# A change to a kernel

A Trainium2 kernel in raw Bass. Each change is traced through the code before it is run; then its result is given, and at the end why.

## The inputs

From the reference program:

~~~python
kernel_name = 'mk_flamingo_gated_d2_seqx_r8_7550d1'
~~~

The reference program's inputs, by name, type and shape:

~~~text
x: float32 [32, 100, 256]
ctx_512: float32 [32, 1444, 64]
g_xattn: float32 [2]
g_ffn: float32 [2]
L0_xattn_Wq: float32 [256, 256]
L0_xattn_Wkv_expand: float32 [512, 64]
L0_xattn_Wout: float32 [256, 256]
L0_ffn_router_w: float32 [8, 256]
L0_ffn_w_gate: float32 [8, 176, 256]
L0_ffn_w_up: float32 [8, 176, 256]
L0_ffn_w_down: float32 [8, 256, 176]
L1_xattn_Wq: float32 [2048, 256]
L1_xattn_w_kc_q: float32 [16, 128, 192]
L1_xattn_w_kc_kv: float32 [16, 128, 64]
L1_xattn_W_qr: float32 [16, 192, 64]
L1_xattn_W_kr: float32 [16, 64, 64]
L1_xattn_Wo: float32 [256, 2048]
L1_ffn_w1: float32 [1024, 256]
L1_ffn_b1: float32 [1024]
L1_ffn_gamma: float32 [1024]
L1_ffn_beta: float32 [1024]
L1_ffn_w2: float32 [256, 1024]
L1_ffn_b2: float32 [256]
~~~

## The kernel

This version passes the check below. Parts that the changes do not touch are left out, as marked.

~~~python
from contextlib import ExitStack
import concourse.bass as bass
from concourse import mybir
F32 = mybir.dt.float32
F32R = mybir.dt.float32r
BF16 = mybir.dt.bfloat16
U32 = mybir.dt.uint32
ALU = mybir.AluOpType
ACT = mybir.ActivationFunctionType
AX = mybir.AxisListType
B, S, D = 32, 100, 256
LK, DL = 1444, 64
G = 4
NG = B // G
T = G * S
KT = D // 128
H = 16
HD = D // H
E, I = 8, 176
# ... lines 20 to 22 left out
HALF = CQ // 2
NT = 12
KP = 121
CH = 2
CQS = H * S // CH
QT = [128] * 6 + [32]
F = 1024
EPS = 1e-5
PRIMED = 1
ROUND = 12582912.0
def keys_of(r):
    return KP if r < 4 else KP - 1
# ... lines 35 to 65 left out
        sb = lambda n, s, d=F32: ctx.enter_context(nc.sbuf_tensor(n, s, d))
        ps = lambda n, s, d=F32: ctx.enter_context(nc.psum_tensor(n, s, d))
        def count(name):
            counters.append(sem(name))
            return counters[-1]
# ... lines 71 to 95 left out
        s_ps = ps("a_s_ps", [128, 4, 512])
        p_ps = ps("a_p_ps", [128, 2, 512])
        o_ps = ps("a_o_ps", [128, 512])
# ... lines 99 to 104 left out
        s_ready, max_ready, diff_ready = count("a_s_ready"), count("a_max_ready"), count("a_diff_ready")
        prob_ready, pt_ready, pt_copied, pv_done = count("a_prob_ready"), count("a_pt_ready"), count("a_pt_copied"), count("a_pv_done")
        rden_ready, cn_ready, ct_ready, ct_copied = count("a_rden_ready"), count("a_cn_ready"), count("a_ct_ready"), count("a_ct_copied")
        f_ready, x_added = count("a_f_ready"), count("a_x_added")
# ... lines 109 to 212 left out
                    def add_x(b):
                        v.wait_ge(f_ready, PRIMED + it * G + b + 1)
                        v.scalar_tensor_tensor(xg(b), f_ps[0:S, 0:D], m.tg[0:S, 0:1], xg(b), ALU.mult, ALU.add).then_inc(x_added, 1)
# ... lines 216 to 391 left out
def phase_moe(nc, outer, sem, io, m):
    counters = []
    with ExitStack() as ctx:
        sb = lambda n, s, d=F32: ctx.enter_context(nc.sbuf_tensor(n, s, d))
        ps = lambda n, s, d=F32: ctx.enter_context(nc.psum_tensor(n, s, d))
        def count(name):
            counters.append(sem(name))
            return counters[-1]
# ... lines 400 to 432 left out
        x_added = count("b_x_added")
# ... lines 434 to 436 left out
        with nc.Block() as block:
# ... lines 438 to 603 left out
            def _(pe):
                parts = ((0, 0), (0, 1), (1, 0))
                def turn_rows(it):
                    pe.wait_ge(xn_ready, PRIMED + (it + 1) * G)
                    for k in range(KT):
                        for j in range(G):
                            mm = pe.transpose(gu_ps[:, 1, k, j * S:(j + 1) * S], xn[:, j, k * 128:(k + 1) * 128], m.ident[0:S, 0:S])
                        mm.then_inc(xt_ps_ready, 1)
# ... lines 612 to 674 left out
def phase_l1_weights(nc, outer, sem, io, m):
    with ExitStack() as ctx:
        sb = lambda n, s, d=F32: ctx.enter_context(nc.sbuf_tensor(n, s, d))
        ps = lambda n, s, d=F32: ctx.enter_context(nc.psum_tensor(n, s, d))
# ... lines 679 to 686 left out
        with nc.Block() as block:
# ... lines 688 to 728 left out
            def _(a):
                for h in range(H):
                    a.wait_ge(m_mm, h + 1)
                    src = b_ps[0:HALF, h % 2, 0:2 * DL].rearrange("p (i d) -> p i d", i=2)
                    a.activation(m.mqk[:, :, h, :], src, ACT.Copy).then_inc(m_out, 1)
                for hh in range(H // 2):
                    a.wait_ge(c_mm, hh + 1)
                    a.activation(m.cvo[:, hh, :], b_ps[:, 2 + hh % 2, 0:D], ACT.Copy).then_inc(c_out, 1)
# ... lines 737 to 743 stand in the diff
    with ExitStack() as ctx:
        counters = []
        sb = lambda n, s, d=F32: ctx.enter_context(nc.sbuf_tensor(n, s, d))
        ps = lambda n, s, d=F32: ctx.enter_context(nc.psum_tensor(n, s, d))
        def count(name):
            counters.append(sem(name))
            return counters[-1]
        qcos, qsin = sb("c_qcos", [HALF, 2, S]), sb("c_qsin", [HALF, 2, S])
        kcos, ksin = sb("c_kcos", [KP, NT, DL]), sb("c_ksin", [KP, NT, DL])
# ... lines 753 to 755 left out
        rc, rs, rot = sb("c_rc", [HALF, 2, T]), sb("c_rs", [HALF, 2, T]), sb("c_rot", [HALF, 4, 2, T])
        q1 = sb("c_q1", [128, G, CH * CQS], F32R)
        q2 = sb("c_q2", [65, G, CH * CQS], F32R)
        kv, kva = sb("c_kv", [KP, NT, DL]), sb("c_kva", [KP, NT, DL])
        val, ones = sb("c_val", [KP, 2, NT, DL]), sb("c_ones", [KP, 32])
# ... lines 761 to 774 stand in the diff
        xt_ps_ready, split_hi, xt_ready = count("c_xt_ps_ready"), count("c_split_hi"), count("c_xt_ready")
        wide_ready, roped, rot_ready = count("c_wide_ready"), count("c_roped"), count("c_rot_ready")
        q_ps_ready, q1_ready, q2_ready = count("c_q_ps_ready"), count("c_q1_ready"), count("c_q2_ready")
# ... lines 778 to 818 stand in the diff
        with nc.Block() as block:
            @block.sync
            def _(sp):
                for c in counters:
                    sp.sem_inc(c, PRIMED)
# ... lines 824 to 827 left out
                def load_keys(b):
                    src = io["ctx_512"][bass.ds(b, 1)].rearrange("b l d -> (b l) d")
                    main = src[0:NT * 120].rearrange("(p r) d -> p r d", r=NT)
                    sp.dma_start(kv[0:120], main).then_inc(kv_loaded, 16)
# ... lines 832 to 838 stand in the diff
                    sp.dma_start(io["den"].rearrange("(p f) -> p f", p=S), rden[:]).then_inc(rdb_row, 16)
                    sp.wait_ge(rdb_row, 16 * (ch + 1))
# ... lines 841 to 851 stand in the diff
                    sp.dma_start(io["spill"][bass.ds(b, 1)].rearrange("b s d -> (b s) d"), xr[:, j, :]).then_inc(x_stored, 16)
                    sp.wait_ge(x_stored, 16 * (b + 1))
                    sp.sem_inc(m.carrier, 1)
                    if more:
                        load_residual(b + G, j)
                def head(gi, prev):
# ... lines 858 to 883 stand in the diff
                sp.dma_start(kcos[:], io["kcos"]).then_inc(t_loaded, 16)
                sp.dma_start(ksin[:], io["ksin"]).then_inc(t_loaded, 16)
                load_keys(0)
# ... lines 887 to 890 left out
                load_keys(1)
                head(0, False)
                with sp.Fori(0, NG - 1) as it:
                    group(it, True)
                    head(it + 1, True)
# ... lines 896 to 902 stand in the diff
                for j in range(G):
                    sp.wait_ge(xr_loaded[j], 16 * NG)
                sp.sem_inc(m.carrier, 1)
                sp.wait_ge(x_stored, 16 * B)
                sp.sem_inc(m.carrier, 1)
            @block.gpsimd
            def _(g):
# ... lines 910 to 930 stand in the diff
                    g.wait_ge(k1_hi, PRIMED + (b + 1) * 3)
                    g.sem_inc(m.carrier, 1)
                    g.tensor_copy(k2[j % 2][0:DL, :], k1[j % 2][0:DL, :]).then_inc(k2_ready, 1)
                def head(gi):
                    for i in range(H):
                        n = gi * H + i
                        if i >= 4:
                            g.wait_ge(q_ps_ready, PRIMED + gi * (H // 2) + i // 2 - 1)
                        for a in range(2):
                            g.wait_ge(roped, PRIMED + 4 * n + 2 * (a + 1))
# ... lines 941 to 960 stand in the diff
                    group(it, True)
                    head(it + 1)
                group(NG - 1, False)
            @block.vector
            def _(v):
# ... lines 966 to 979 left out
                def split_keys(b, j):
                    for k in range(3):
                        cols = slice(k * 4 * KP, (k + 1) * 4 * KP)
                        v.wait_ge(k1_hi, PRIMED + b * 3 + k + 1)
                        v.tensor_tensor(k1[j % 2][DL:128, cols], m_ps[0:DL, k, 0:4 * KP], k1[j % 2][0:DL, cols].bitcast(F32),
                                        ALU.subtract).then_inc(k1_ready, 1)
                def reduce_max(ch, c, t):
                    n = QT[t]
                    v.wait_ge(maxs_ready, PRIMED + ch * NQT + t + 1)
                    v.tensor_reduce(mneg[0:n, c, t:t + 1], m_ps[0:n, :, 0:4 * KP], AX.XY, ALU.max, negate=True).then_inc(mneg_ready, 1)
                def invert(ch):
                    v.wait_ge(den_loaded, 64 * (ch + 1))
                    v.reciprocal(rden[:], den[:]).then_inc(rden_ready, 1)
                def normalise(ch, c):
                    v.wait_ge(rdb_loaded, 32 * (ch + 1))
                    v.tensor_tensor(ct[:, c, :], onum[:], rdb[:], ALU.mult).then_inc(ct_ready, 1)
                def add_x(b, j, n):
# ... lines 997 to 1010 stand in the diff
                        for a in range(2):
                            if i >= 1:
                                v.wait_ge(rot_ready, PRIMED + 2 * n - 1 + a)
                            for dst, tab, half in ((rc, qcos, a), (rs, qsin, 1 - a)):
                                v.tensor_tensor(dst[:, a, :].rearrange("p (b s) -> p b s", b=G),
                                                wide_bank(i, half)[0:HALF, 0:T].rearrange("p (b s) -> p b s", b=G),
# ... lines 1017 to 1054 stand in the diff
                    v.memset(k2[i][DL:DL + 1, :].bitcast(F32), 1.0).then_inc(consts, 1)
                v.memset(ones[:], 1.0).then_inc(consts, 1)
# ... lines 1057 to 1060 left out
                head(0, False)
                with v.Fori(0, NG - 1) as it:
# ... lines 1063 to 1068 stand in the diff
                v.wait_ge(x_added, PRIMED + B)
            @block.scalar
            def _(a):
                def copy_queries(gi, pair):
                    a.wait_ge(q_ps_ready, PRIMED + gi * (H // 2) + pair + 1)
                    a.sem_inc(m.carrier, 1)
# ... lines 1075 to 1081 stand in the diff
                        a.activation(k1[j % 2][0:DL, k * 4 * KP:(k + 1) * 4 * KP], m_ps[0:DL, k, 0:4 * KP], ACT.Copy).then_inc(k1_hi, 1)
                def drain(ch):
# ... lines 1084 to 1120 stand in the diff
                    pe.wait_ge(xn_ready, PRIMED + (n + 1) * G)
                    for k in range(KT):
                        for j in range(G):
                            mm = pe.transpose(m_ps[:, k, j * S:(j + 1) * S], xa[:, j, k * 128:(k + 1) * 128], m.ident[0:S, 0:S])
                        mm.then_inc(xt_ps_ready, 1)
                def turn_keys(b, j):
                    pe.wait_ge(kva_ready, PRIMED + (b + 1) * 2)
                    pe.sem_inc(m.carrier, 1)
                    for k in range(3):
                        for r in range(4 * k, 4 * k + 4):
                            mm = pe.transpose(m_ps[0:DL, k, (r - 4 * k) * KP:(r - 4 * k + 1) * KP], kva[:, r, :], m.ident[0:KP, 0:KP])
# ... lines 1132 to 1147 stand in the diff
                        mm = pe.matmul(m_ps[0:S, 2, 0:D], ct[:, hh // 4, (hh % 4) * S:(hh % 4 + 1) * S], m.cvo[:, hh, :], start=(hh == 0), stop=(hh == H // 2 - 1))
                    mm.then_inc(f_ready, 1)
                def head(gi, prev):
# ... lines 1151 to 1158 stand in the diff
                                    mm = pe.matmul(wide_bank(i, a)[0:HALF, 0:T], m.a[w][:, k, HEADS[i], a * HALF:(a + 1) * HALF], xt[x][:, k, :],
                                                   start=(q == 0 and k == 0), stop=(q == 2 and k == KT - 1))
                        mm.then_inc(wide_ready, 1)
                    def absorbed(pair):
                        n = gi * (H // 2) + pair
                        pe.wait_ge(rot_ready, PRIMED + 4 * (n + 1))
                        if pair >= 1:
# ... lines 1166 to 1251 stand in the diff
                with pe.Fori(0, NG - 1) as it:
# ... lines 1253 to 1258 stand in the diff
    P = 128
    NTL = B * S // P
    CK = 5
# ... lines 1262 to 1264 left out
    with ExitStack() as ctx:
        counters = []
        sb = lambda n, s, d=F32: ctx.enter_context(nc.sbuf_tensor(n, s, d))
        ps = lambda n, s, d=F32: ctx.enter_context(nc.psum_tensor(n, s, d))
        def count(name):
            counters.append(sem(name))
            return counters[-1]
        rows = sb("d_rows", [P, NTL, D])
# ... lines 1273 to 1275 left out
        ones = sb("d_ones", [128, 128])
# ... lines 1277 to 1308 left out
        y_ready, x_added, stored, res_ready = count("d_y_ready"), count("d_x_added"), sem("d_stored"), count("d_res_ready")
# ... lines 1310 to 1312 left out
        with nc.Block() as block:
# ... lines 1314 to 1366 left out
            def _(v):
# ... lines 1368 to 1372 left out
                def rows_ahead(c):
                    tiles = slice(c * CK, (c + 1) * CK)
# ... lines 1375 to 1518 left out
            def _(pe):
                def turn_rows(c):
                    pe.wait_ge(vec, PRIMED + (c + 1) * NX)
                    for k in range(KT):
                        if c * KT + k > 0:
                            pe.wait_ge(xt_ready, PRIMED + c * KT + k)
                        for j in range(CK):
                            mm = pe.transpose(t_ps[:, 0, j * P:(j + 1) * P], xq[:, j, k * 128:(k + 1) * 128], identb[:])
                        mm.then_inc(xt_ps_ready, 1)
# ... lines 1528 to 1564 left out
def build(nc, io):
    with ExitStack() as outer:
        sb = lambda n, s, d=F32: outer.enter_context(nc.sbuf_tensor(n, s, d))
        sem = lambda n: outer.enter_context(nc.semaphore(n))
# ... lines 1569 to 1572 left out
        m.carrier = sem("wait_carrier")
        io["spill"] = nc.dram_tensor("x_spill", (B, S, D), F32, kind="Internal").ap()
        io["den"] = nc.dram_tensor("l1_denominators", (CQS,), F32, kind="Internal").ap()
# ... lines 1576 to 1607 left out
    rows = np.zeros((40, E * I), np.float32)
    for e in range(E):
        rows[e] = rows[32 + e] = row_expert == e
# ... lines 1611 to 1623 left out
def kernel(**inputs):
# ... lines 1625 to 1647 left out
    for n, v in lay.items():
        arrays[f"in_{n}"] = v
        io[n] = nc.dram_tensor(f"in_{n}", v.shape, F32, kind="ExternalInput").ap()
    io["out"] = nc.dram_tensor("out_rows", (B, S, D), F32, kind="ExternalOutput").ap()
# ... lines 1652 to 1654 left out
~~~

## The check

Each version is built for the chip and then run in the instruction-level simulator with its race detector on. The run must end, and the outputs must be finite and agree with the reference within bounds. A version can fail by a data race, a semaphore race, a deadlock, NaN or inf, wrong values, a read of memory that it has not written, or a refusal by the build. The simulator fills memory that was never written with NaN and refuses most reads of bytes that still belong to an earlier tile.

## Change 1, to the kernel above

~~~diff
--- before.py
+++ after.py
@@ -737,7 +737,8 @@
 def phase_l1_attention(nc, outer, sem, io, m):
     NQT = len(QT)
     NU = G * CH * NT
-    LAG = 2
+    NP, CP, BP = NU // 2, NT // 2, CH * NT // 2
+    ACC = CP - 1
     CT = CH * NT
     HEADS = [2 * i for i in range(H // 2)] + [2 * i + 1 for i in range(H // 2)]
     HALFQ, QUART = CQS // 2, CQS // 4
@@ -761,14 +762,13 @@
         k1 = [sb(f"c_k1{i}", [128, NT * KP], F32R) for i in range(2)]
         k2 = [sb(f"c_k2{i}", [65, NT * KP], F32R) for i in range(2)]
         mneg = sb("c_mneg", [128, 2, NQT], F32R)
-        p = sb("c_p", [KP, 3, CQS])
+        p, psum, acc = sb("c_p", [KP, 4, CQS]), sb("c_psum", [KP, 2, CQS]), sb("c_acc", [KP, CQS])
         onum, oden, rdb, ct = sb("c_onum", [128, HALFQ]), sb("c_oden", [128, QUART]), sb("c_rdb", [128, HALFQ]), sb("c_ct", [128, 2, HALFQ])
         den, rden = sb("c_den", [S, CQS // S]), sb("c_rden", [S, CQS // S])
-        s_ps = ps("c_s_ps", [128, 3, 512])
+        s_ps = ps("c_s_ps", [128, 4, 512])
         o_ps = ps("c_o_ps", [128, 512])
-        d_ps = ps("c_d_ps", [128, 512])
         m_ps = ps("c_m_ps", [128, 3, 512])
-        wide_bank = lambda i, a: (s_ps[:, 2 * (i % 2) + a, :] if (i % 2, a) != (1, 1) else o_ps[:, :])
+        wide_bank = lambda i, a: s_ps[:, 2 * (i % 2) + a, :]
         t_loaded, consts = sem("c_t_loaded"), count("c_consts")
         xa_loaded, xr_loaded, x_stored = sem("c_xa_loaded"), [sem(f"c_xr_loaded{j}") for j in range(G)], sem("c_x_stored")
         ln, rstd_ready, xn_ready = count("c_ln"), count("c_rstd_ready"), count("c_xn_ready")
@@ -778,41 +778,44 @@
         kv_loaded, kv_roped, kva_ready = sem("c_kv_loaded"), count("c_kv_roped"), count("c_kva_ready")
         v_ready = count("c_v_ready")
         kt_ready, k1_hi, k1_ready, k2_ready = count("c_kt_ready"), count("c_k1_hi"), count("c_k1_ready"), count("c_k2_ready")
-        maxs_ready, mneg_ready, row_loaded = count("c_maxs_ready"), count("c_mneg_ready"), sem("c_row_loaded")
+        maxs_ready, mneg_ready, row_loaded = count("c_maxs_ready"), count("c_mneg_ready"), [sem(f"c_row_loaded{i}") for i in range(CH)]
         s_ready, exp_ready = count("c_s_ready"), count("c_exp_ready")
+        psum_ready, acc_ready, den_done, od_ready = count("c_psum_ready"), count("c_acc_ready"), count("c_den_done"), count("c_od_ready")
         pv_done, on_ready, rden_ready, ct_ready = count("c_pv_done"), count("c_on_ready"), count("c_rden_ready"), count("c_ct_ready")
         den_loaded, rdb_row, rdb_loaded = sem("c_den_loaded"), sem("c_rdb_row"), sem("c_rdb_loaded")
         f_ready, x_added = count("c_f_ready"), count("c_x_added")
         parts = ((0, 0), (0, 1), (1, 0))
-        HEAD_MAX, HEAD_PROJECT = (4, 6, 7, 9, 10, 11, 12), 5
+        HEAD_DEN, HEAD_KEYS, HEAD_PROJECT, HEAD_MAX = 1, 2, 6, (4, 7, 8, 10, 11, 12, 13)
         MAX_FIRST = len([i for i in HEAD_MAX if i < HEAD_PROJECT])
         def beside_head(i):
-            todo = []
-            if i == 1:
-                todo.append(("keys", 0))
+            if i == HEAD_DEN:
+                return ("den", -1)
+            if i == HEAD_KEYS:
+                return ("keys", 0)
             if i == HEAD_PROJECT:
-                todo.append(("project", -1))
+                return ("project", -1)
             if i in HEAD_MAX:
-                todo.append(("max", 0, 0, HEAD_MAX.index(i)))
-            return todo
-        LATER, NEXT = (0, 1, 2, 4, 5, 6, 7), (13, 14, 16, 17, 18, 20, 21)
-        def beside_tile(j, c, r):
-            at, todo = c * NT + r, []
-            if at in LATER:
-                todo.append(("max", j, 1, LATER.index(at)))
-            if at == 9 and j > 0:
-                todo.append(("project", j - 1))
-            if j + 1 < G:
-                if at == 11:
-                    todo.append(("keys", j + 1))
-                if at in NEXT:
-                    todo.append(("max", j + 1, 0, NEXT.index(at)))
-            elif at == 17:
-                todo.append(("rows",))
-            return todo
-        def tiles():
-            for u in range(NU):
-                yield u, u // CT, u // NT % CH, u % NT
+                return ("max", 0, 0, HEAD_MAX.index(i))
+            return ("none",)
+        FIRST, LATER, NEXT = (1, 2, 3, 4, 5, 6, 7), (0, 1, 3, 4, 5, 6, 7), (10, 11, 13, 15, 17, 19, 20)
+        def beside(j, slot):
+            later = LATER if j > 0 else FIRST
+            if slot in later:
+                return ("max", j, 1, later.index(slot))
+            if slot == 2 or slot == 14:
+                return ("den", (j * CH + slot // 14) - 1)
+            if slot == 9 and j > 0:
+                return ("project", j - 1)
+            if slot == 8 and j + 1 < G:
+                return ("keys", j + 1)
+            if slot in NEXT and j + 1 < G:
+                return ("max", j + 1, 0, NEXT.index(slot))
+            if slot == 17:
+                return ("rows",)
+            return ("none",)
+        def pairs():
+            for u in range(NP):
+                yield u, u // BP, u // CP % CH, u % CP
         def head_cols(i):
             h = HEADS[i]
             return slice((h % 2) * CQS + (h // 2) * S, (h % 2) * CQS + (h // 2 + 1) * S)
@@ -832,7 +835,7 @@
                     sp.dma_start(kv[120:121, 0:4, :], src[1440:1444].unsqueeze(0)).then_inc(kv_loaded, 16)
                     sp.dma_start(kv[120:121, 4:NT, :], src[1432:1440].unsqueeze(0)).then_inc(kv_loaded, 16)
                 def spread_denominators(ch):
-                    sp.wait_ge(on_ready, PRIMED + (ch + 1) * 2)
+                    sp.wait_ge(od_ready, PRIMED + ch + 1)
                     for i in range(4):
                         sp.dma_start(den[i * S // 4:(i + 1) * S // 4, :], oden[32 * i:32 * i + 1, :].rearrange("o (p f) -> o p f", p=S // 4)).then_inc(den_loaded, 16)
                     sp.wait_ge(rden_ready, PRIMED + ch + 1)
@@ -841,11 +844,11 @@
                     sp.wait_ge(ct_ready, PRIMED + ch)
                     for i in range(2):
                         sp.dma_start(rdb[i * DL:(i + 1) * DL, :], io["den"][i * HALFQ:(i + 1) * HALFQ].partition_broadcast(DL)).then_inc(rdb_loaded, 16)
-                def load_row(ch, j, c):
-                    sp.wait_ge(mneg_ready, PRIMED + (ch + 1) * NQT)
-                    sp.sem_inc(m.carrier, 1)
-                    for t in range(NQT):
-                        sp.dma_start(q2[DL:DL + 1, j, c * CQS + t * 128:c * CQS + t * 128 + QT[t]].bitcast(F32), mneg[0:QT[t], c, t:t + 1].bitcast(F32)).then_inc(row_loaded, 16)
+                def load_row(ch, j, c, t0, t1):
+                    for t in range(t0, t1):
+                        sp.wait_ge(mneg_ready, PRIMED + ch * NQT + t + 1)
+                        sp.sem_inc(m.carrier, 1)
+                        sp.dma_start(q2[DL:DL + 1, j, c * CQS + t * 128:c * CQS + t * 128 + QT[t]].bitcast(F32), mneg[0:QT[t], c, t:t + 1].bitcast(F32)).then_inc(row_loaded[c], 16)
                 def store_rows(b, j, more):
                     sp.wait_ge(x_added, PRIMED + b + 1)
                     sp.sem_inc(m.carrier, 1)
@@ -858,26 +861,29 @@
                     if prev:
                         spread_denominators(gi * G * CH - 1)
                         store_rows(gi * G - 1, G - 1, True)
-                    load_row(gi * G * CH, 0, 0)
+                    load_row(gi * G * CH, 0, 0, 0, NQT)
                 def group(it, more):
                     for j in range(G):
                         b = it * G + j
+                        load_row(b * CH + 1, j, 1, 0, 2)
                         if j > 0:
                             spread_denominators(b * CH - 1)
-                        load_row(b * CH + 1, j, 1)
+                        load_row(b * CH + 1, j, 1, 2, NQT)
+                        if more or j + 2 < G:
+                            sp.wait_ge(kva_ready, PRIMED + (b + 2) * 2)
+                            sp.sem_inc(m.carrier, 1)
+                            load_keys(b + 2)
                         if j > 0:
                             store_rows(b - 1, j - 1, more)
                         if j == 0 and more:
                             sp.wait_ge(xt_ps_ready, PRIMED + (it + 1) * KT)
                             sp.sem_inc(m.carrier, 1)
                             load_rows(it + 1)
+                        if j + 1 < G:
+                            load_row((b + 1) * CH, j + 1, 0, 0, 3)
                         spread_denominators(b * CH)
                         if j + 1 < G:
-                            load_row((b + 1) * CH, j + 1, 0)
-                        if more or j + 2 < G:
-                            sp.wait_ge(kva_ready, PRIMED + (b + 2) * 2)
-                            sp.sem_inc(m.carrier, 1)
-                            load_keys(b + 2)
+                            load_row((b + 1) * CH, j + 1, 0, 3, NQT)
                 load_rows(0)
                 sp.dma_start(qcos[:], io["qcos"]).then_inc(t_loaded, 16)
                 sp.dma_start(qsin[:], io["qsin"]).then_inc(t_loaded, 16)
@@ -896,7 +902,8 @@
                 group(NG - 1, False)
                 spread_denominators(B * CH - 1)
                 store_rows(B - 1, G - 1, False)
-                sp.wait_ge(row_loaded, B * CH * NQT * 16)
+                for c in range(CH):
+                    sp.wait_ge(row_loaded[c], B * NQT * 16)
                 sp.wait_ge(kv_loaded, B * 48)
                 sp.wait_ge(t_loaded, 16 * 4)
                 sp.wait_ge(xa_loaded, 16 * NG)
@@ -910,21 +917,24 @@
                 def deviation(n):
                     g.wait_ge(ln, PRIMED + (n + 1) * (2 * G + 1))
                     g.tensor_tensor(rstd[:], ve[:], m.mhalf[0:S, 0:G], ALU.pow).then_inc(rstd_ready, 1)
-                def rotate_keys(b):
-                    if not isinstance(b, int):
-                        g.wait_ge(kt_ready, PRIMED + b * 3)
-                    g.wait_ge(kv_loaded, (b + 1) * 48)
-                    g.wait_ge(v_ready, PRIMED + b)
-                    g.tensor_tensor(kva[:], kv[:], kcos[:], ALU.mult).then_inc(kv_roped, 1)
-                    g.wait_ge(kv_roped, PRIMED + 2 * b + 1)
-                    g.tensor_tensor(kv[:], kv[:], ksin[:], ALU.mult).then_inc(kv_roped, 1)
-                    g.wait_ge(kv_roped, PRIMED + 2 * b + 2)
-                    for a in range(2):
-                        c0 = slice(a * DL // 2, (a + 1) * DL // 2)
-                        c1 = slice((1 - a) * DL // 2, (2 - a) * DL // 2)
-                        g.tensor_tensor(kva[:, :, c0], kva[:, :, c0], kv[:, :, c1], ALU.add).then_inc(kva_ready, 1)
+                def rotate_keys(b, a):
+                    if a == 0:
+                        if not isinstance(b, int):
+                            g.wait_ge(kt_ready, PRIMED + b * 3)
+                        g.wait_ge(kv_loaded, (b + 1) * 48)
+                        g.wait_ge(v_ready, PRIMED + b)
+                        g.tensor_tensor(kva[:], kv[:], kcos[:], ALU.mult).then_inc(kv_roped, 1)
+                    if a == 1:
+                        g.wait_ge(kv_roped, PRIMED + 2 * b + 1)
+                        g.tensor_tensor(kv[:], kv[:], ksin[:], ALU.mult).then_inc(kv_roped, 1)
+                    if a == 2:
+                        g.wait_ge(kv_roped, PRIMED + 2 * b + 2)
+                        for i in range(2):
+                            c0 = slice(i * DL // 2, (i + 1) * DL // 2)
+                            c1 = slice((1 - i) * DL // 2, (2 - i) * DL // 2)
+                            g.tensor_tensor(kva[:, :, c0], kva[:, :, c0], kv[:, :, c1], ALU.add).then_inc(kva_ready, 1)
+                def place_values(b, i):
                     g.wait_ge(kva_ready, PRIMED + 2 * b + 2)
-                def place_values(b, i):
                     g.sem_inc(m.carrier, 1)
                     g.tensor_copy(val[:, i, :, :], kva[:]).then_inc(v_ready, 1)
                 def copy_keys(b, j):
@@ -941,20 +951,30 @@
                             g.tensor_tensor(rot[:, i % 4, a, :], rc[:, a, :], rs[:, a, :], ALU.add).then_inc(rot_ready, 1)
                         if i == 5:
                             copy_keys(gi * G, 0)
+                def add_pair(it, u, j, c, q):
+                    k = keys_of(2 * q)
+                    g.wait_ge(exp_ready, PRIMED + 4 * (it * NP + u + 1))
+                    g.wait_ge(acc_ready, PRIMED + ACC * ((it * G + j) * CH + c) + max(q - 2, 1) * (q > 1))
+                    g.sem_inc(m.carrier, 1)
+                    g.tensor_tensor(psum[0:k, u % 2, :], p[0:k, 2 * u % 4, :], p[0:k, (2 * u + 1) % 4, :], ALU.add).then_inc(psum_ready, 1)
                 def group(it, more):
-                    for j in range(G):
-                        b = it * G + j
+                    for u, j, c, q in pairs():
+                        b, at = it * G + j, c * CP + q
+                        add_pair(it, u, j, c, q)
                         if more or j + 1 < G:
-                            rotate_keys(b + 1)
-                            g.wait_ge(pv_done, PRIMED + b * CT)
-                            place_values(b + 1, (j + 1) % 2)
-                        if j + 1 < G:
+                            if at < 3:
+                                rotate_keys(b + 1, at)
+                            if at == 4:
+                                g.wait_ge(pv_done, PRIMED + b * CT)
+                                place_values(b + 1, (j + 1) % 2)
+                        if at == 5 and j + 1 < G:
                             copy_keys(b + 1, j + 1)
-                        elif more:
+                        if at == 5 and j + 1 == G and more:
                             deviation(it + 1)
                 deviation(0)
                 g.wait_ge(t_loaded, 16 * 4)
-                rotate_keys(0)
+                for i in range(3):
+                    rotate_keys(0, i)
                 place_values(0, 0)
                 head(0)
                 with g.Fori(0, NG - 1) as it:
@@ -997,14 +1017,25 @@
                     v.wait_ge(f_ready, PRIMED + b + 1)
                     v.wait_ge(xr_loaded[j], 16 * (n + 1))
                     v.scalar_tensor_tensor(xr[:, j, :], m_ps[0:S, 2, 0:D], m.tg[0:S, 1:2], xr[:, j, :], ALU.mult, ALU.add).then_inc(x_added, 1)
+                def add_sums(ch, q, n):
+                    k = keys_of(2 * q)
+                    v.wait_ge(psum_ready, PRIMED + n + 1)
+                    if q == 1:
+                        v.wait_ge(den_done, PRIMED + ch)
+                        v.tensor_tensor(acc[0:k, :], psum[0:k, 0, :], psum[0:k, 1, :], ALU.add).then_inc(acc_ready, 1)
+                    if q > 1:
+                        v.wait_ge(acc_ready, PRIMED + ACC * ch + q - 1)
+                        v.tensor_tensor(acc[0:k, :], acc[0:k, :], psum[0:k, q % 2, :], ALU.add).then_inc(acc_ready, 1)
                 def head(gi, prev):
                     def low_queries(pair):
                         v.wait_ge(q1_ready, PRIMED + 4 * (gi * (H // 2) + pair + 1))
                         v.sem_inc(m.carrier, 1)
                         for half in range(2):
                             rows = slice(half * DL, (half + 1) * DL)
-                            v.tensor_tensor(q2[0:DL, :, head_cols(2 * pair + half)], d_ps[rows, 0:T].rearrange("p (b s) -> p b s", b=G),
+                            v.tensor_tensor(q2[0:DL, :, head_cols(2 * pair + half)], o_ps[rows, 0:T].rearrange("p (b s) -> p b s", b=G),
                                             q1[rows, :, head_cols(2 * pair + half)].bitcast(F32), ALU.subtract).then_inc(q2_ready, 1)
+                    if prev:
+                        add_sums(gi * G * CH - 1, CP - 1, gi * NP - 1)
                     for i in range(H):
                         n = gi * H + i
                         v.wait_ge(wide_ready, PRIMED + n + 1)
@@ -1017,38 +1048,40 @@
                                                 tab[:, half, :].unsqueeze(1).broadcast_to((HALF, G, S)), ALU.mult).then_inc(roped, 1)
                         if i >= 3 and i % 2 == 1:
                             low_queries(i // 2 - 1)
-                        if prev and i == 1:
+                        if prev and i == 3:
                             invert(gi * G * CH - 1)
-                        if prev and i == 4:
+                        if prev and i == 5:
                             normalise(gi * G * CH - 1, 1)
-                        for what, *at in beside_head(i):
-                            if what == "keys":
-                                split_keys(gi * G, 0)
-                            if what == "project" and prev:
-                                add_x(gi * G - 1, G - 1, gi - 1)
-                            if what == "max":
-                                reduce_max(gi * G * CH, 0, at[2])
+                        what, *at = beside_head(i)
+                        if what == "keys":
+                            split_keys(gi * G, 0)
+                        if what == "project" and prev:
+                            add_x(gi * G - 1, G - 1, gi - 1)
+                        if what == "max":
+                            reduce_max(gi * G * CH, 0, at[2])
                     low_queries(H // 2 - 1)
                 def group(it, more):
-                    for u, j, c, r in tiles():
-                        n = it * NU + u
+                    for u, j, c, q in pairs():
                         ch = (it * G + j) * CH + c
-                        if (j, c) != (0, 0) and r == 3:
-                            invert(ch - 1)
-                        if (j, c) != (0, 0) and r == 6:
+                        if (j, c) != (0, 0) and q == 4:
                             normalise(ch - 1, 1 - c)
-                        for what, *at in beside_tile(j, c, r):
+                        for half in range(2):
+                            what, *at = beside(j, (u % BP) * 2 + half)
                             if what == "keys":
                                 split_keys(it * G + at[0], at[0])
                             if what == "max":
                                 reduce_max((it * G + at[0]) * CH + at[1], at[1], at[2])
                             if what == "project":
                                 add_x(it * G + at[0], at[0], it)
-                            if what == "rows" and more:
+                            if what == "rows" and j == G - 1 and more:
                                 split_rows(it + 1)
-                        if more and (j, c, r) == (G - 1, 0, 8):
+                            if half == 0 and u > 0:
+                                add_sums(ch if q > 0 else ch - 1, (q - 1) % CP, it * NP + u - 1)
+                        if (j, c) != (0, 0) and q == 2:
+                            invert(ch - 1)
+                        if more and (j, c, q) == (G - 1, 0, 4):
                             row_stats(it + 1)
-                        if more and (j, c, r) == (G - 1, 1, 0):
+                        if more and (j, c, q) == (G - 1, 1, 0):
                             normalise_rows(it + 1)
                 row_stats(0)
                 for i in range(2):
@@ -1063,6 +1096,7 @@
                     group(it, True)
                     head(it + 1, True)
                 group(NG - 1, False)
+                add_sums(B * CH - 1, CP - 1, NG * NP - 1)
                 invert(B * CH - 1)
                 normalise(B * CH - 1, 1)
                 add_x(B - 1, G - 1, NG - 1)
@@ -1075,7 +1109,7 @@
                     for i in range(2):
                         for half in range(2):
                             a.activation(q1[half * DL:(half + 1) * DL, :, head_cols(2 * pair + i)],
-                                         d_ps[i * DL:(i + 1) * DL, 0:T].rearrange("p (b s) -> p b s", b=G), ACT.Copy).then_inc(q1_ready, 1)
+                                         o_ps[i * DL:(i + 1) * DL, 0:T].rearrange("p (b s) -> p b s", b=G), ACT.Copy).then_inc(q1_ready, 1)
                 def copy_keys(b, j):
                     for k in range(3):
                         a.wait_ge(kt_ready, PRIMED + b * 3 + k + 1)
@@ -1084,37 +1118,50 @@
                     a.wait_ge(pv_done, PRIMED + (ch + 1) * NT)
                     a.wait_ge(ct_ready, PRIMED + ch)
                     a.activation(onum[:], o_ps[:, 0:HALFQ], ACT.Copy).then_inc(on_ready, 1)
-                    a.activation(oden[:], d_ps[:, 0:QUART], ACT.Copy).then_inc(on_ready, 1)
-                def head(gi):
+                def drain_sums(ch):
+                    a.wait_ge(den_done, PRIMED + ch + 1)
+                    a.wait_ge(den_loaded, 64 * ch)
+                    a.sem_inc(m.carrier, 1)
+                    a.activation(oden[:], m_ps[:, 0, 0:QUART], ACT.Copy).then_inc(od_ready, 1)
+                def head(gi, prev):
                     for i in range(H):
                         if i >= 3 and i % 2 == 1:
                             copy_queries(gi, i // 2 - 1)
-                        for what, *at in beside_head(i):
-                            if what == "keys":
-                                copy_keys(gi * G, 0)
+                        what, *at = beside_head(i)
+                        if what == "den" and prev:
+                            drain_sums(gi * G * CH - 1)
+                        if what == "keys":
+                            copy_keys(gi * G, 0)
                     copy_queries(gi, H // 2 - 1)
                 def group(it):
-                    for u, j, c, r in tiles():
-                        n = it * NU + u
-                        ch, k = (it * G + j) * CH + c, keys_of(r)
-                        for i in range(2):
-                            a.wait_ge(s_ready, PRIMED + 2 * n + i + 1)
-                            if u >= 3:
-                                a.wait_ge(pv_done, PRIMED + n - 2)
-                            else:
-                                a.wait_ge(pv_done, PRIMED + it * NU)
-                            a.activation(p[0:k, u % 3, i * CQS // 2:(i + 1) * CQS // 2], s_ps[0:k, (2 * u + i) % 3, 0:CQS // 2], ACT.Exp).then_inc(exp_ready, 1)
-                        if (j, c) != (0, 0) and r == LAG - 1:
+                    for u, j, c, q in pairs():
+                        ch, k = (it * G + j) * CH + c, keys_of(2 * q)
+                        for w in range(2 * u, 2 * u + 2):
+                            n = it * NU + w
+                            for i in range(2):
+                                a.wait_ge(s_ready, PRIMED + 2 * n + i + 1)
+                                if w >= 4:
+                                    a.wait_ge(pv_done, PRIMED + n - 3)
+                                    a.wait_ge(psum_ready, PRIMED + it * NP + u - 1)
+                                else:
+                                    a.wait_ge(pv_done, PRIMED + it * NU)
+                                    a.wait_ge(psum_ready, PRIMED + it * NP)
+                                a.activation(p[0:k, w % 4, i * HALFQ:(i + 1) * HALFQ], s_ps[0:k, (2 * w + i) % 4, 0:HALFQ], ACT.Exp).then_inc(exp_ready, 1)
+                        if (j, c) != (0, 0) and q == 0:
                             drain(ch - 1)
-                        for what, *at in beside_tile(j, c, r):
+                        for half in range(2):
+                            what, *at = beside(j, (u % BP) * 2 + half)
+                            if what == "den" and at[0] >= 0:
+                                drain_sums(it * G * CH + at[0])
                             if what == "keys":
                                 copy_keys(it * G + at[0], at[0])
                     drain((it * G + G) * CH - 1)
-                head(0)
+                head(0, False)
                 with a.Fori(0, NG - 1) as it:
                     group(it)
-                    head(it + 1)
+                    head(it + 1, True)
                 group(NG - 1)
+                drain_sums(B * CH - 1)
             @block.tensor
             def _(pe):
                 def turn_rows(n):
@@ -1132,16 +1179,16 @@
                         mm.then_inc(kt_ready, 1)
                 def maxima(b, j, c, t):
                     ch, n = b * CH + c, QT[t]
-                    if t > 0:
-                        pe.wait_ge(mneg_ready, PRIMED + ch * NQT + t)
-                    elif c == 0:
-                        pe.wait_ge(k1_ready, PRIMED + (b + 1) * 3)
-                    else:
-                        pe.wait_ge(mneg_ready, PRIMED + ch * NQT)
+                    pe.wait_ge(mneg_ready, PRIMED + ch * NQT + t)
                     for k in range(3):
                         mm = pe.matmul(m_ps[0:n, k, 0:4 * KP], q1[:, j, c * CQS + t * 128:c * CQS + t * 128 + n],
                                        k1[j % 2][:, k * 4 * KP:(k + 1) * 4 * KP], start=True, stop=True)
                     mm.then_inc(maxs_ready, 1)
+                def sums(ch):
+                    pe.wait_ge(acc_ready, PRIMED + ACC * (ch + 1))
+                    for q in range(4):
+                        mm = pe.matmul(m_ps[q * 32:(q + 1) * 32, 0, 0:QUART], ones[:], acc[:, q * QUART:(q + 1) * QUART], start=True, stop=True)
+                    mm.then_inc(den_done, 1)
                 def project(b):
                     pe.wait_ge(ct_ready, PRIMED + (b + 1) * CH)
                     for hh in range(H // 2):
@@ -1151,8 +1198,6 @@
                     def wide(i):
                         if i >= 2:
                             pe.wait_ge(roped, PRIMED + 4 * (gi * H + i - 1))
-                        elif i == 1 and prev:
-                            pe.wait_ge(on_ready, PRIMED + gi * G * CH * 2)
                         for a in range(2):
                             for q, (w, x) in enumerate(parts):
                                 for k in range(KT):
@@ -1166,86 +1211,112 @@
                             pe.wait_ge(q1_ready, PRIMED + 4 * n)
                             pe.wait_ge(q2_ready, PRIMED + 2 * n)
                         elif prev:
-                            pe.wait_ge(on_ready, PRIMED + gi * G * CH * 2)
+                            pe.wait_ge(on_ready, PRIMED + gi * G * CH)
                         for a in range(2):
                             for half in range(2):
                                 i = 2 * pair + half
-                                mm = pe.matmul(d_ps[half * DL:(half + 1) * DL, 0:T], m.mqk[:, a, HEADS[i], :], rot[:, i % 4, a, :], start=(a == 0), stop=(a == 1))
+                                mm = pe.matmul(o_ps[half * DL:(half + 1) * DL, 0:T], m.mqk[:, a, HEADS[i], :], rot[:, i % 4, a, :], start=(a == 0), stop=(a == 1))
                         mm.then_inc(q_ps_ready, 1)
                     pe.wait_ge(xt_ready, PRIMED + (gi + 1) * KT)
                     for i in range(H):
                         wide(i)
                         if i >= 3 and i % 2 == 1:
                             absorbed(i // 2 - 1)
-                        for what, *at in beside_head(i):
-                            if what == "keys":
-                                turn_keys(gi * G, 0)
-                            if what == "project" and prev:
-                                pe.wait_ge(mneg_ready, PRIMED + gi * G * CH * NQT + MAX_FIRST)
-                                project(gi * G - 1)
-                            if what == "max":
-                                needed = min((128 * at[2] + 127) // S, H // 2 - 1)
-                                pe.wait_ge(q1_ready, PRIMED + 4 * (gi * (H // 2) + needed // 2 + 1))
-                                if at[2] == MAX_FIRST and prev:
-                                    pe.wait_ge(x_added, PRIMED + gi * G)
-                                maxima(gi * G, 0, 0, at[2])
+                        what, *at = beside_head(i)
+                        if what == "den" and prev:
+                            sums(gi * G * CH - 1)
+                        if what == "keys":
+                            if prev:
+                                pe.wait_ge(od_ready, PRIMED + gi * G * CH)
+                            turn_keys(gi * G, 0)
+                        if what == "project" and prev:
+                            pe.wait_ge(k1_ready, PRIMED + (gi * G + 1) * 3)
+                            pe.wait_ge(mneg_ready, PRIMED + gi * G * CH * NQT + MAX_FIRST)
+                            project(gi * G - 1)
+                        if what == "max":
+                            needed = min((128 * at[2] + 127) // S, H // 2 - 1)
+                            pe.wait_ge(q1_ready, PRIMED + 4 * (gi * (H // 2) + needed // 2 + 1))
+                            if at[2] == 0:
+                                pe.wait_ge(k1_ready, PRIMED + (gi * G + 1) * 3)
+                            if at[2] == MAX_FIRST and prev:
+                                pe.wait_ge(x_added, PRIMED + gi * G)
+                            maxima(gi * G, 0, 0, at[2])
                     absorbed(H // 2 - 1)
-                    pe.wait_ge(q1_ready, PRIMED + 2 * (gi + 1) * H)
-                    pe.wait_ge(q2_ready, PRIMED + (gi + 1) * H)
                 def group(it, more):
-                    def scores(u, j, c, r):
+                    def scores(w, j, c, r):
                         k = keys_of(r)
                         if r == 0:
-                            pe.wait_ge(row_loaded, 16 * NQT * ((it * G + j) * CH + c + 1))
+                            pe.wait_ge(row_loaded[c], 16 * NQT * (it * G + j + 1))
                             pe.sem_inc(m.carrier, 1)
                             pe.wait_ge(k2_ready, PRIMED + it * G + j + 1)
+                            if j == 0:
+                                pe.wait_ge(q1_ready, PRIMED + 2 * it * H + H * (c + 1))
+                                pe.wait_ge(q2_ready, PRIMED + it * H + H // 2 * (c + 1))
                         for i in range(2):
-                            at = 2 * u + i
-                            if at >= 3:
-                                pe.wait_ge(exp_ready, PRIMED + 2 * it * NU + at - 2)
-                            cols = slice(c * CQS + i * CQS // 2, c * CQS + (i + 1) * CQS // 2)
-                            o = s_ps[0:k, at % 3, 0:CQS // 2]
+                            at = 2 * w + i
+                            if at >= 4:
+                                pe.wait_ge(exp_ready, PRIMED + 2 * it * NU + at - 3)
+                            cols = slice(c * CQS + i * HALFQ, c * CQS + (i + 1) * HALFQ)
+                            o = s_ps[0:k, at % 4, 0:HALFQ]
                             pe.matmul(o, k1[j % 2][:, r * KP:r * KP + k], q1[:, j, cols], start=True, stop=False)
                             mm = pe.matmul(o, k2[j % 2][:, r * KP:r * KP + k], q2[:, j, cols], start=False, stop=True)
                             mm.then_inc(s_ready, 1)
-                    def values(u, j, c, r):
-                        n, k = it * NU + u, keys_of(r)
+                    def values(w, j, c, r):
+                        n, k = it * NU + w, keys_of(r)
                         pe.wait_ge(exp_ready, PRIMED + 2 * n + 2)
                         if r == 0 and c == 0:
                             pe.wait_ge(v_ready, PRIMED + it * G + j + 1)
+                        if r == 0 and (j, c) == (0, 0):
+                            pe.wait_ge(q2_ready, PRIMED + (it + 1) * H)
                         if r == 0 and (j, c) != (0, 0):
-                            pe.wait_ge(on_ready, PRIMED + ((it * G + j) * CH + c) * 2)
+                            pe.wait_ge(on_ready, PRIMED + (it * G + j) * CH + c)
                         for i in range(2):
-                            pe.matmul(o_ps[i * DL:(i + 1) * DL, 0:HALFQ], val[0:k, j % 2, r, :], p[0:k, u % 3, i * HALFQ:(i + 1) * HALFQ],
-                                      start=(r == 0), stop=(r == NT - 1))
-                        for q in range(4):
-                            mm = pe.matmul(d_ps[q * 32:(q + 1) * 32, 0:QUART], ones[0:k, :], p[0:k, u % 3, q * QUART:(q + 1) * QUART],
+                            mm = pe.matmul(o_ps[i * DL:(i + 1) * DL, 0:HALFQ], val[0:k, j % 2, r, :], p[0:k, w % 4, i * HALFQ:(i + 1) * HALFQ],
                                            start=(r == 0), stop=(r == NT - 1))
                         mm.then_inc(pv_done, 1)
-                    def beside(j, c, r):
-                        for what, *at in beside_tile(j, c, r):
-                            if what == "keys":
-                                pe.wait_ge(mneg_ready, PRIMED + ((it * G + j) * CH + 2) * NQT)
+                    def job(j, slot):
+                        b = it * G + j
+                        what, *at = beside(j, slot)
+                        if what == "den" and at[0] >= 0:
+                            if slot == 2:
+                                pe.wait_ge(mneg_ready, PRIMED + (b * CH + 1) * NQT + LATER.index(1) + 1)
+                            elif j + 1 < G:
+                                pe.wait_ge(mneg_ready, PRIMED + (b + 1) * CH * NQT + NEXT.index(13) + 1)
+                            else:
+                                pe.wait_ge(x_added, PRIMED + b)
+                            sums(it * G * CH + at[0])
+                        if what == "keys":
+                            pe.wait_ge(mneg_ready, PRIMED + (b * CH + 2) * NQT)
+                            turn_keys(it * G + at[0], at[0])
+                        if what == "project":
+                            if j + 1 < G:
+                                pe.wait_ge(k1_ready, PRIMED + (b + 2) * 3)
+                            else:
+                                pe.wait_ge(mneg_ready, PRIMED + (b * CH + 2) * NQT)
+                            project(it * G + at[0])
+                        if what == "max":
+                            if at[1:] == [0, 0]:
+                                pe.wait_ge(k1_ready, PRIMED + (b + 2) * 3)
                                 if j > 0:
-                                    pe.wait_ge(x_added, PRIMED + it * G + j)
-                                turn_keys(it * G + at[0], at[0])
-                            if what == "max":
-                                maxima(it * G + at[0], *at)
-                            if what == "project":
-                                pe.wait_ge(mneg_ready, PRIMED + ((it * G + j) * CH + 2) * NQT)
-                                project(it * G + at[0])
-                            if what == "rows" and more:
-                                pe.wait_ge(x_added, PRIMED + it * G + j)
-                                turn_rows(it + 1)
-                    late = []
-                    for u, j, c, r in tiles():
-                        scores(u, j, c, r)
-                        if len(late) == LAG:
-                            values(*late.pop(0))
-                        late.append((u, j, c, r))
-                        beside(j, c, r)
-                    for at in late:
-                        values(*at)
+                                    pe.wait_ge(x_added, PRIMED + b)
+                            if at[1:] == [1, 0] and j == 0:
+                                pe.wait_ge(q1_ready, PRIMED + 2 * (it + 1) * H)
+                            if (slot == 3 and j > 0) or slot == 15:
+                                pe.wait_ge(od_ready, PRIMED + b * CH + slot // 15)
+                            maxima(it * G + at[0], *at)
+                        if what == "rows" and j == G - 1 and more:
+                            pe.wait_ge(od_ready, PRIMED + b * CH + 1)
+                            turn_rows(it + 1)
+                    for u, j, c, q in pairs():
+                        for w in (2 * u, 2 * u + 1):
+                            scores(w, j, c, w % NT)
+                        job(j, (u % BP) * 2)
+                        if u > 0:
+                            for w in (2 * u - 2, 2 * u - 1):
+                                values(w, w // CT, w // NT % CH, w % NT)
+                        job(j, (u % BP) * 2 + 1)
+                    for w in (NU - 2, NU - 1):
+                        values(w, G - 1, CH - 1, w % NT)
                 pe.wait_ge(consts, PRIMED + 3)
                 turn_rows(0)
                 head(0, False)
@@ -1253,6 +1324,9 @@
                     group(it, True)
                     head(it + 1, True)
                 group(NG - 1, False)
+                pe.wait_ge(x_added, PRIMED + B - 1)
+                sums(B * CH - 1)
+                pe.wait_ge(od_ready, PRIMED + B * CH)
                 project(B - 1)
 def phase_l1_ffn(nc, outer, sem, io, m):
     FT = F // 128
~~~

### Trace

1. The hunks, in order.
   - Constants: `NP, CP, BP` = 48, 6, 12 and `ACC` = 5.
   - Buffers: `p` goes from 3 to 4 slots. `psum` (2 slots) and `acc` are new. `s_ps` has 4 banks and `d_ps` is gone.
   - `wide_bank` lies wholly in `s_ps`. `row_loaded` becomes one semaphore per c. New counters are `psum_ready`, `acc_ready`, `den_done` and `od_ready`.
   - The schedule becomes `beside_head` and `beside(j, slot)`, with 24 slots per j.
   - SP: split `load_row`, and `spread_denominators` waits on `od_ready`.
   - Pool: three-step `rotate_keys`, plus `add_pair`.
   - Vector: `add_sums`, and moved `invert` and `normalise`.
   - Scalar: `drain_sums`; query copies read `o_ps`.
   - Tensor: `sums` into `m_ps` bank 0, a paired loop, and the end-of-head waits on q1/q2 moved into `group`.

2. Space and operands. PSUM is 4 + 1 + 3 = 8 banks, which fits. SBUF grows by 3200 (`p`) + 6400 (`psum`) + 3200 (`acc`) = 12800 B per partition. `CQ` and other declarations are left out, so no total can be formed. `add_pair` touches SBUF only, so Pool's lack of PSUM access is respected. `sums` multiplies `ones[:]` [121,32] by `acc` [121,200] into four 32-partition quadrants of bank 0, 800 B wide. These are distinct quadrants, so each `start=True` clears only its own bits.

3. Rows of `acc`. Pairs q=0,1 cover r=0..3 with k=121; q≥2 has k=120. Does `acc` row 120 get written? At q=1, `acc[0:121] = psum 0 + psum 1` writes it, and later adds leave it alone. Both members of a pair share k. Parity also holds: u = 12j+6c+q, so `u % 2` equals `q % 2`.

4. Reuse of `psum`. `add_pair` waits for `ACC*ch + max(q-2, 1)*(q > 1)`. After `add_sums(ch, q)` the count is 5ch+q.
   - q=2 overwrites slot 0, read by the q=1 add: waits +1.
   - q=3 overwrites slot 1, read by the same add: waits +1.
   - q=5 needs the q=3 add: waits +3.
   - q=0 waits for all of the previous chunk.

   Vector's own read-after-write on `acc` waits `ACC*ch + q - 1`. The q=1 overwrite waits `den_done` ≥ ch, meaning `sums(ch-1)` has completed. All are closed.

5. Reuse of `p`. For w=4 of a group, `pv_done` n−3 means w=0's values are done. `psum_ready` it*48+u−1 at u=2 is 1, so pair 0 has been added. For w<4 the waits cover the whole previous group. Pool's `exp_ready` of 4(u+1) matches four activations per pair.

6. Reuse of `s_ps`. Bank `at % 4` waits for `exp_ready` at−3; at=4 needs 1, which is at=0's activation. On entering a group, were the wide banks of i=14,15 read? `absorbed(7)` waits for all `rot_ready`, and each rotation waits for `roped`, so yes. On entering a head, the last `values` waited for every exp.

7. `o_ps` now serves queries and values. Head pair 0 waits `on_ready` ≥ gi*8, matching one increment per drain. Later pairs wait on q1 and q2. The group's first `values` waits `q2_ready` ≥ (it+1)*16, and those subtracts followed q1. Chunk 0 consists of pairs 0..3, because `HEADS` takes even heads first: q1 16 and q2 8, exactly the waits for c=0. The c=1 scores wait for 32 and 16, and the first c=1 maximum waits q1 at 32.

8. `m_ps` bank 0 for j=1.
   - Slots 0,1 are maxima. Slot 2 waits mneg +2, then runs `sums(ch-1)`. Slot 3 waits `od_ready` b*2, the count after that drain.
   - Slots 3..7 are maxima; slot 8 waits for all seven, then turns keys.
   - Slot 9 `project` waits `k1_ready` (b+2)*3, so the banks have been read. Slot 10 waits `x_added` b.
   - Slots 10, 11, 13 are maxima; slot 14 waits mneg +3; slot 15 waits `od_ready` b*2+1.

   For j=3, slot 9 waits on the maxima, slot 14 on `x_added` b, and slot 17 (rows) on `od_ready`. For j=0, slot 2 is a maximum because FIRST is tested earlier; the prior group's last sum is in the head.

9. Head: i=1 `sums` follows the `xt_ready` wait; i=2 keys wait `od_ready` gi*8; i=4 maximum waits k1; i=6 project waits k1 and mneg +1; i=7 waits `x_added`. Queries needed by maxima at i=7, 8, 10, 11, 12, 13 are pairs 1, 1, 2, 3, 3, 3; pair 3 is absorbed at i=9. The order is satisfiable.

10. `spread_denominators` no longer waits for `on_ready`. Can `normalise` read `onum` early? Scalar runs `drain(ch-1)` at q=0, or at the group's end for its last chunk, and `drain_sums(ch-1)` at q=1, in the next head or at the kernel's end. The Trainium skill's PSUM page states that the ScalarE queue is strict FIFO, which by itself speaks of issue. Inside a group a firmer chain exists: `values` r=0 waits `on_ready`, its `pv_done` gates the exp four tiles later, and vector sees that exp through `psum_ready` before q=4. At the kernel's end only the engine's own order puts the `onum` copy before `od_ready`. There two DMA round trips and a reciprocal also separate copy from reader, so this spot is thin but ordered by one in-order engine.

11. `oden` is rewritten after `den_loaded` 64*ch, all four earlier DMAs. `mneg[:, c, t]` is rewritten only after a maximum that PE issues after waiting for the full `row_loaded[c]`. Each c counts 16*7 per b; the next b's DMAs on that c start after the previous total was waited on. So the split semaphore is never met by a foreign increment.

12. Cycles between engines. At j>0:
   - Vector adds pair 5 of the old chunk at pair 0, after slot 0. That slot needs scores of pair 0, which need only earlier exps.
   - PE slot 2 gets `acc_ready`. Scalar drains at pair 1 and SP spreads after loading t=0,1, which are slots 0,1.
   - Vector inverts at the end of pair 2 and normalises at the start of pair 4, and PE projects at slot 9.

   In the second half SP loads t=0..2 (slots 10, 11, 13) before spreading slot 14's sum, and the inversion ends pair 8. SP's `load_keys(b+2)` waits for kva of b+1, finished by Pool in pair 2. No cycle appears.

13. Pool pieces. `rotate_keys` runs at `at` 0, 1, 2, and `place_values` carries the `kva_ready` wait plus `pv_done` b*24, which frees the `val` slot. In the last group the integer b skips `kt_ready`, but `copy_keys` for the previous b waited on `k1_hi`, after that transpose. `deviation` at 5 follows vector's `row_stats` at q=4, and `normalise_rows` comes at pair 6.

14. Tail. PE waits `x_added` 31, runs `sums(63)`, waits `od_ready` 64, then projects after ct. Vector has `add_sums(63, 5, 383)` before `invert`; scalar ends with `drain_sums(63)`. The counts agree.

15. Weighing. No certain fault was found. The riskiest new access is `sums` into the shared bank 0, closed by the mneg, `x_added` or (in the head) `xt_ready` waits before and `od_ready` after. Residual doubts are the unseen SBUF total and the `onum` ordering at the end. The forecast is that the version passes.

Verdict before the run: it passes the check (chance of passing: 84 in 100).

### Result

The version passed the check. It also gave the right result on a Trainium2 chip.

## Why change 1 passed

A near version failed with a semaphore race:

~~~text
SemaphoreRace: PE (I-10546) waits for semaphore $196 c_row_loaded >= 224, which can be met by SP (I-3351) (incremented it to 128), SP (I-3356) (incremented it to 144), SP (I-3361) (incremented it to 160), SP (I-3366) (incremented it to 176), SP (I-3371) (incremented it to 192), SP (I-3376) (incremented it to 208), SP (I-3381) (incremented it to 224) and also by SP (I-3356) (incremented it to 144), SP (I-3361) (incremented it to 160), SP (I-3366) (incremented it to 176), SP (I-3371) (incremented it to 192), SP (I-3376) (incremented it to 208), SP (I-3381) (incremented it to 224), SP (I-3430) (incremented it to 240): on hardware the wait may pass after either.
~~~

From that version to this one:

~~~diff
--- before.py
+++ after.py
@@ -779,5 +779,5 @@
         v_ready = count("c_v_ready")
         kt_ready, k1_hi, k1_ready, k2_ready = count("c_kt_ready"), count("c_k1_hi"), count("c_k1_ready"), count("c_k2_ready")
-        maxs_ready, mneg_ready, row_loaded = count("c_maxs_ready"), count("c_mneg_ready"), sem("c_row_loaded")
+        maxs_ready, mneg_ready, row_loaded = count("c_maxs_ready"), count("c_mneg_ready"), [sem(f"c_row_loaded{i}") for i in range(CH)]
         s_ready, exp_ready = count("c_s_ready"), count("c_exp_ready")
         psum_ready, acc_ready, den_done, od_ready = count("c_psum_ready"), count("c_acc_ready"), count("c_den_done"), count("c_od_ready")
@@ -849,5 +849,5 @@
                         sp.wait_ge(mneg_ready, PRIMED + ch * NQT + t + 1)
                         sp.sem_inc(m.carrier, 1)
-                        sp.dma_start(q2[DL:DL + 1, j, c * CQS + t * 128:c * CQS + t * 128 + QT[t]].bitcast(F32), mneg[0:QT[t], c, t:t + 1].bitcast(F32)).then_inc(row_loaded, 16)
+                        sp.dma_start(q2[DL:DL + 1, j, c * CQS + t * 128:c * CQS + t * 128 + QT[t]].bitcast(F32), mneg[0:QT[t], c, t:t + 1].bitcast(F32)).then_inc(row_loaded[c], 16)
                 def store_rows(b, j, more):
                     sp.wait_ge(x_added, PRIMED + b + 1)
@@ -903,5 +903,6 @@
                 spread_denominators(B * CH - 1)
                 store_rows(B - 1, G - 1, False)
-                sp.wait_ge(row_loaded, B * CH * NQT * 16)
+                for c in range(CH):
+                    sp.wait_ge(row_loaded[c], B * NQT * 16)
                 sp.wait_ge(kv_loaded, B * 48)
                 sp.wait_ge(t_loaded, 16 * 4)
@@ -1246,5 +1247,5 @@
                         k = keys_of(r)
                         if r == 0:
-                            pe.wait_ge(row_loaded, 16 * NQT * ((it * G + j) * CH + c + 1))
+                            pe.wait_ge(row_loaded[c], 16 * NQT * (it * G + j + 1))
                             pe.sem_inc(m.carrier, 1)
                             pe.wait_ge(k2_ready, PRIMED + it * G + j + 1)
~~~

The easiest place to break is the row of negated maxima, copied into `q2` by DMA. In `group`, SP runs `load_row((b + 1) * CH, j + 1, 0, 0, 3)`, which starts each of its three copies once that copy's own maximum, from slot 10, 11 or 13, is reduced. PE waits for the c=1 row only at slot 12, in `scores` with r = 0. So the next item's first c=0 copy can be in flight before that wait.

With one `row_loaded`, the near version's first c=1 wait is 16*7*2 = 224. The message shows it met by the copies counted to 128 through 224, or by those to 144 through 240. I-3430, which brings 240, is likely the next item's t=0 copy. The DMA skill page gives the rule: DMAs in flight on one semaphore can fill each other's count, so the wait may pass with a copy of the wanted row missing.

`then_inc(row_loaded[c], 16)` and `pe.wait_ge(row_loaded[c], 16 * NQT * (it * G + j + 1))` separate the streams. On c=0, the next item's copies need a maximum that PE issues at slot 10 or in the next head, after its c=0 wait at slot 0. On c=1 they need one from slot 0 or 1 of the next item, after the wait at slot 12. Each total therefore has only its own seven copies behind it.

The trace in hindsight. The forecast was right. Step 11 decided it: "the next b's DMAs on that c start after the previous total was waited on", which holds for both c. It did not name the overlap at slots 10 and 11 that makes one semaphore race.

Step 10 has a false count: "two DMA round trips". Three DMA stages stand between the copies and `normalise`: `den_loaded`, `rdb_row` and `rdb_loaded`. Step 12 says that the scores of pair 0 "need only earlier exps", which is too narrow: at r = 0 `scores` also waits for `row_loaded[c]` and `k2_ready`.

Two doubts were open. The build accepted the SBUF total, which rested on left-out lines. The simulator accepted the `onum` ordering at the end, and the chip run gave right results, though that is no proof of order.

To carry over. When a schedule change lets DMAs of the next stream start before the consumer's wait on the current one, check whether both increment one semaphore. For each wait, name the instruction that holds the next increment back until the wait has passed or until the increments that it counts have been made.
